# A change to a kernel

A Trainium2 kernel in raw Bass. Each change is traced through the code before it is run; then its result is given, and at the end why.

## The inputs

From the reference program:

~~~python
kernel_name = 'mk_hybrid_d2_jaxref_r8_2926e0'
~~~

The reference program's inputs, by name, type and shape:

~~~text
L0_attn_a_x: float32 [1, 2048, 128]
L0_attn_a_w_qkv: float32 [384, 128]
L0_attn_a_w_out: float32 [128, 128]
L0_attn_a_q_norm_w: float32 [8]
L0_attn_a_k_norm_w: float32 [8]
L0_attn_b_W_qk: float32 [128, 256]
L0_attn_b_b_qk: float32 [256]
L0_attn_b_W_v: float32 [128, 256]
L0_attn_b_b_v: float32 [256]
L0_attn_b_W_g: float32 [128, 256]
L0_attn_b_b_g: float32 [256]
L0_attn_b_W_o: float32 [256, 128]
L0_attn_b_b_o: float32 [128]
L0_ffn_Win: float32 [128, 64]
L0_ffn_bin_: float32 [64]
L0_ffn_W1: float32 [64, 16]
L0_ffn_b1: float32 [64, 16]
L0_ffn_W2: float32 [64, 16]
L0_ffn_b2: float32 [64]
L0_ffn_Wout: float32 [64, 128]
L0_ffn_bout: float32 [128]
L1_attn_a_W_qkv: float32 [384, 128]
L1_attn_a_W_out: float32 [128, 128]
L1_attn_b_time_decay: float32 [128]
L1_attn_b_time_first: float32 [128]
L1_attn_b_time_mix_k: float32 [1, 1, 128]
L1_attn_b_time_mix_v: float32 [1, 1, 128]
L1_attn_b_time_mix_r: float32 [1, 1, 128]
L1_attn_b_Wk: float32 [128, 128]
L1_attn_b_Wv: float32 [128, 128]
L1_attn_b_Wr: float32 [128, 128]
L1_attn_b_Wo: float32 [128, 128]
L1_ffn_ln1_w: float32 [128]
L1_ffn_ln1_b: float32 [128]
L1_ffn_ln2_w: float32 [128]
L1_ffn_ln2_b: float32 [128]
L1_ffn_conv_w: float32 [128, 1, 3]
L1_ffn_attn_w: float32 [128, 384]
L1_ffn_proj_w: float32 [128, 128]
L1_ffn_router_w: float32 [128, 4]
L1_ffn_expert_wv: float32 [4, 128, 1024]
L1_ffn_expert_proj: float32 [4, 512, 128]
~~~

## The kernel

This version passes the check below. Parts that the changes do not touch are left out, as marked.

~~~python
import numpy as np
import concourse.bass as bass
from concourse import mybir
from contextlib import ExitStack
F32 = mybir.dt.float32
BF16 = mybir.dt.bfloat16
ACT = mybir.ActivationFunctionType
ALU = mybir.AluOpType
AX = mybir.AxisListType
T, C, H = 2048, 128, 16
P = 128
NT = T // P
D = C // H
BANK = 512
QC = BANK // P
NQ = T // BANK
NEG = -1e30
PARTS = 3
KROWS = PARTS * PARTS * D
SHIFT = 2
VD = 16
HG = 4
# ... lines 23 to 28 left out
        self.sem, self.sent = sem, 0
    def at(self, n):
        return n + self.sent if self.sent else n
    def done(self, n):
        self.sent += n
class Kernel:
    def __init__(self, nc, ctx):
        self.nc, self.ctx, self.counters, self.count = nc, ctx, {}, 0
    def counter(self, name):
        if name not in self.counters:
            self.counters[name] = Counter(self.ctx.enter_context(self.nc.semaphore(name)))
        return self.counters[name]
    def sb(self, name, shape, dtype=F32, ctx=None):
        self.count += 1
        return (ctx or self.ctx).enter_context(self.nc.sbuf_tensor(f"{name}_{self.count}", shape, dtype))
    def ps(self, name, shape, ctx, dtype=F32):
        self.count += 1
        return ctx.enter_context(self.nc.psum_tensor(f"{name}_{self.count}", shape, dtype))
class Chain:
    def __init__(self, eng, counter):
        self.eng, self.counter, self.n = eng, counter, 0
    def __call__(self, ins):
        self.n += 1
        ins.then_inc(self.counter.sem, 1)
        self.eng.wait_ge(self.counter.sem, self.counter.at(self.n))
# ... lines 54 to 58 left out
def load_k(eng, tile, k_dram, g, parts, cols, sig):
    rows = k_dram.rearrange("(g h d) a t -> g (d a) h t", h=HG, d=D)
    for a in parts:
        eng.dma_start(tile[a * PARTS * D:(a + 1) * PARTS * D, :, cols], rows[g][:, :, cols]).then_inc(sig.sem, 16)
def load_q(eng, tile, q_dram, g, which, cols, sig):
    rows = q_dram.rearrange("(h d) a t -> h a d t", d=D)
    for h, a in which:
        at = slice(a * PARTS * D, (a + 1) * PARTS * D)
        eng.dma_start(tile[at, h, cols], bcast(rows[g * HG + h, a][:, cols], 1, PARTS)).then_inc(sig.sem, 16)
Q_ROWS = [(h, a) for a in range(PARTS) for h in range(HG)]
NROWS = PARTS + len(Q_ROWS)
FIRST_COLS, OTHER_COLS, ALL_COLS = slice(0, BANK), slice(BANK, T), slice(0, T)
# ... lines 71 to 76 stand in the diff
        maskf = k.sb("mask_f32", [P, P], F32, ctx)
        tp = k.ps("weight_t", [P, BANK], ctx)
        loaded, turned, kept = k.counter("loaded"), k.counter("weights_turned"), k.counter("weights_kept")
        plain = [
            (w["X"][:], d["x"].rearrange("o (t p) c -> p (o t) c", p=P)),
# ... lines 82 to 90 left out
        with nc.Block() as block:
            @block.sync
            def _(sp):
                with nc.allow_non_contiguous_dma(reason="per-channel vectors"):
                    for dst, src in plain:
                        sp.dma_start(dst, src).then_inc(loaded.sem, 16)
                sp.wait_ge(loaded.sem, loaded.at(16 * len(plain)))
# ... lines 98 to 104 left out
            def _(act):
                act.wait_ge(turned.sem, turned.at(1))
                nc.scalar.copy(w["wT"][:, 0:QC, :].rearrange("p a b -> p (a b)"), tp[:]).then_inc(kept.sem, 1)
# ... lines 108 to 116 left out
def rest_loads(d, w):
# ... lines 118 to 157 left out
        at = slice(half * M0, half * M0 + M0)
# ... lines 159 to 167 left out
def layer_norm(k, src, dst, ident, dst_t=None, affine=None, eps=1e-5):
    nc = k.nc
    with ExitStack() as ctx:
# ... lines 171 to 175 left out
        tp = k.ps("ln_t", [P, NQ, BANK], ctx)
        step, var_ready, std_ready, scale_ready = (k.counter("ln_" + n) for n in ("step", "var", "std", "scale"))
        names = ("dve", "act")
        rows, turned, kept = ([k.counter(f"ln_{what}_{n}") for n in names] for what in ("rows", "turned", "kept"))
# ... lines 180 to 242 left out
def transpose_stage(k, jobs, ident):
    nc = k.nc
    with ExitStack() as ctx:
        tp = k.ps("turn", [P, 4, BANK], ctx)
# ... lines 247 to 264 left out
def output_stage(k, w, pairs, x, turns=()):
    nc = k.nc
    with ExitStack() as ctx:
        src_t = [k.sb(f"turned{n}", [P, T], F32, ctx) for n in range(len(pairs))]
        tp = k.ps("turn", [P, 4, BANK], ctx)
# ... lines 270 to 315 left out
def project_stage(k, jobs, add_to=False):
    nc = k.nc
    with ExitStack() as ctx:
# ... lines 319 to 321 left out
        with nc.Block() as block:
            @block.tensor
            def _(pe):
                for n, ((chunks, dst, bias), i) in enumerate(units):
                    if n >= 8:
                        pe.wait_ge(kept.sem, kept.at(n - 7))
                    width = chunks[0][1].shape[-1]
# ... lines 329 to 333 left out
            def _(dve):
                for n, ((chunks, dst, bias), i) in enumerate(units):
                    width = chunks[0][1].shape[-1]
                    dve.wait_ge(ready.sem, ready.at(n + 1))
                    o = out[:, n % 8, 0:width]
# ... lines 339 to 343 left out
                        ins = nc.vector.tensor_copy(dst[:, i, :], o)
# ... lines 345 to 351 stand in the diff
    units = [(job, i) for i in range(NT) for job in jobs]
# ... lines 353 to 363 stand in the diff
        loaded = k.counter("loaded")
        projected, evacuated = k.counter("qkv_projected"), k.counter("qkv_evacuated")
        ready = [k.counter(f"qk_ready_{n}") for n in "qk"]
        rounded = [k.counter(f"part_rounded{a}") for a in range(2)]
# ... lines 368 to 375 stand in the diff
            tables = {n: (k.sb(f"cos_{n}", [P, NT, D], F32, ctx), k.sb(f"sin_{n}", [P, NT, D], F32, ctx)) for n in "qk"}
            sq = k.sb("qk_squared", [P, 2, QC, 2 * C], F32, ctx)
# ... lines 378 to 381 left out
        def tiles(c):
# ... lines 383 to 385 left out
        def wait_raw(eng, c):
            eng.wait_ge(evacuated.sem, evacuated.at(NU * c + NU))
# ... lines 388 to 395 left out
        def make_ready(eng, chain, s, c, tmp):
# ... lines 397 to 400 left out
            else:
                if c > 0:
                    eng.wait_ge(ready[s].sem, ready[s].at(c))
# ... lines 404 to 408 left out
        def normalise(eng, s, c):
            xs = x_of(s, c).rearrange("p t (h d) -> p t h d", d=D)
            eng.tensor_tensor(xs, xs, bcast(rms[:, c, :, s, :], 3, D), ALU.mult).then_inc(ready[s].sem, 1)
        with nc.Block() as block:
            @block.tensor
            def _(pe):
                def project(c):
                    for n in range(NU * c, NU * c + NU):
# ... lines 417 to 419 left out
                        width = chunks[0][1].shape[-1]
# ... lines 421 to 424 left out
                def turn(c):
                    for a in range(PARTS):
                        if c > 0:
                            pe.wait_ge(copied[a].sem, copied[a].at(c))
                        for s in range(2):
# ... lines 430 to 433 left out
                            for i in range(QC):
                                ins = nc.tensor.transpose(tp[a][:, s, i * P:(i + 1) * P], parts[:, c % 2, s, a, i, :], w["ident16"][:])
                        ins.then_inc(turned[a].sem, 1)
                for n in range(NQ + 2):
                    if n < NQ:
                        project(n)
                    if n >= 2:
# ... lines 441 to 447 stand in the diff
                    c = n - 1
                    if 0 <= c < NQ:
                        for s in range(2):
# ... lines 451 to 453 left out
                            nc.scalar.copy(parts[:, c % 2, s, 0], x_of(s, c)).then_inc(rounded[0].sem, 1)
                    if n < NQ and not biased:
                        for u in range(NU * n, NU * n + NU):
                            (_, dst, _), i = units[u]
                            act.wait_ge(projected.sem, projected.at(u + 1))
                            nc.scalar.copy(dst[:, i, :], out[u % BANKS][:, 0:dst.shape[-1]]).then_inc(evacuated.sem, 1)
                    if n < NQ and norm:
# ... lines 461 to 463 left out
                        nc.scalar.activation(sq[:, n % 2], qkv[:, tiles(n), 0:2 * C], ACT.Square).then_inc(squared.sem, 1)
                    if 0 <= c < NQ:
                        for s in range(2):
# ... lines 467 to 469 left out
                            nc.scalar.copy(parts[:, c % 2, s, 1], rest[:, c % 2, s]).then_inc(rounded[1].sem, 1)
# ... lines 471 to 476 left out
            def cut_rest(eng, ops, s, c):
                if 0 <= c < NQ:
                    eng.wait_ge(rounded[0].sem, rounded[0].at(2 * c + s + 1))
# ... lines 480 to 539 left out
            def _(sp):
                if rows:
                    pad_rows(sp, w, *rows, padded)
                with nc.allow_non_contiguous_dma(reason="per-channel vectors"):
                    for dst, src in loads:
                        sp.dma_start(dst, src).then_inc(loaded.sem, 16)
                for c in range(NQ):
                    for a in range(PARTS):
# ... lines 548 to 560 stand in the diff
        projected.done(len(units))
        evacuated.done(len(units))
        for a in range(2):
            ready[a].done(NQ)
            rounded[a].done(2 * NQ)
            left[a].done(2 * NQ)
# ... lines 567 to 574 stand in the diff
            weighted.done(1)
            for sig in (squared, ms_ready, rms_ready, inverted):
                sig.done(NQ)
UNITS = [(g, j if g % 2 == 0 else NQ - 1 - j) for g in range(NG) for j in range(NQ)]
LOAD_STEPS = 10
def attention_plan():
    steps = [(u, kt) for u, (_, j) in enumerate(UNITS) for kt in range(QC * (j + 1))]
# ... lines 582 to 584 left out
    for u, (_, j) in enumerate(UNITS):
# ... lines 586 to 595 left out
    ring, at = [], 0
# ... lines 597 to 615 left out
def attention_stage(k, w, v, parts_dram, first_rows, scale, y):
# ... lines 617 to 622 left out
    with ExitStack() as ctx:
# ... lines 624 to 633 left out
        ring = [k.ps(f"stat{n}", [P, BANK], ctx) for n in range(RBANKS)]
        sc = [k.ps(f"score{n}", [P, 2, BANK], ctx) for n in range(2)]
        acc = k.ps("pv", [P, BANK], ctx)
# ... lines 637 to 642 stand in the diff
        max_step, max_ready = k.counter("max_step"), k.counter("row_max_ready")
        scored, expd, pv_done = k.counter("scores_ready"), k.counter("probs_ready"), k.counter("pv_done")
        out_copied, cut = k.counter("pv_copied_out"), k.counter("probs_masked")
        v_cleared, v_ready, acc_cleared = k.counter("v_cleared"), k.counter("v_ready"), k.counter("acc_cleared")
        NL = NROWS * 16
        NPOOL = 5 * 16
        OWN = [n for n, item in enumerate(RING) if item[2] == "max" and item[4][2] == UNITS[item[3]][1]]
# ... lines 650 to 655 left out
        with nc.Block() as block:
            @block.sync
            def _(sp):
                def load_group(g):
                    if g >= GBUFS:
                        sp.wait_ge(scored.sem, scored.at(2 * LAST[(g - GBUFS + 1) * NQ - 1] + 2))
                        sp.dma_start(uq[g % GBUFS][KROWS:ROWS].rearrange("r h t -> r (h t)"), w["pad"][0].partition_broadcast(SHIFT)).then_inc(cleared[g % GBUFS].sem, 16)
                    load_k(sp, uk[g % GBUFS], parts_dram[1], g, range(PARTS), ALL_COLS, loaded[g % GBUFS])
                    load_q(sp, uq[g % GBUFS], parts_dram[0], g, Q_ROWS, ALL_COLS, loaded[g % GBUFS])
                def load_shift(u):
                    at = [n for n, item in enumerate(RING) if item[2] == "shift" and item[3] == u][0]
                    g, j = UNITS[u]
                    sp.wait_ge(stat_used.sem, stat_used.at(at + 1))
# ... lines 669 to 674 stand in the diff
                pad_rows(sp, w, uq[1], uk[1], padded[1])
                load_group(1)
# ... lines 677 to 681 left out
                    else:
                        load_group(what)
# ... lines 684 to 689 stand in the diff
                        pool.wait_ge(expd.sem, expd.at(2 * t + hp + 1))
                        tile = probs[:, (2 * t + hp) % PSLOTS, :, 0:P]
# ... lines 692 to 697 stand in the diff
                def copy_out(u):
                    act.wait_ge(pv_done.sem, pv_done.at(LAST[u] + 1))
                    if u >= 1:
                        at = [n for n, item in enumerate(RING) if item[2] == "out" and item[3] == u - 1][0]
                        act.wait_ge(stat_full.sem, stat_full.at(at + 1))
                    nc.scalar.copy(ot[:], acc[:]).then_inc(out_copied.sem, 1)
                for t in range(NS):
                    for hp in range(2):
# ... lines 706 to 709 left out
                        width = BANK - first_col(t)
                        nc.scalar.activation(probs[:, n % PSLOTS, :, 0:width], sc[hp][:, :, 0:width], ACT.Exp, scale=scale).then_inc(expd.sem, 1)
# ... lines 712 to 715 left out
            def _(pe):
                def max_unit(n, u, h, s, c):
                    g, j = UNITS[u]
                    b, at = g % GBUFS, j * BANK + s * P
                    own = c == j
                    width = (s + 1) * P if own else BANK
# ... lines 722 to 725 left out
                def shift_unit(n, u):
                    rows = SHIFT * HG * QC
                    nc.tensor.transpose(ring[n % RBANKS][0:rows, 0:P // 2].bitcast(BF16), mxb[:, u % 2, :], w["ident16"][:]).then_inc(stat_full.sem, 1)
# ... lines 729 to 804 left out
            def _(dve):
# ... lines 806 to 810 left out
                def max_unit(n, u, h, s, c):
# ... lines 812 to 814 left out
                    if c == j:
                        width = (s + 1) * P
# ... lines 817 to 833 left out
                def shift_unit(n, u):
                    if u >= 2:
                        dve.wait_ge(shift_in[u % 2].sem, shift_in[u % 2].at(HG * 16 * (u // 2)))
                    rows = mxt.shape[0]
# ... lines 838 to 855 left out
        for sig in padded:
# ... lines 857 to 861 left out
        for sig in shift_in:
# ... lines 863 to 872 left out
        for sig in (v_cleared, v_ready, acc_cleared):
# ... lines 874 to 941 left out
def chunk_stage(k, w, kk, v, q_t, k_t, width, keep, out, inner=True):
# ... lines 943 to 947 left out
    with ExitStack() as ctx:
# ... lines 949 to 967 left out
        with nc.Block() as block:
# ... lines 969 to 990 left out
            def _(pe):
# ... lines 992 to 1015 left out
                def finish(i, slot, first_two=False):
# ... lines 1017 to 1020 left out
                    if inner:
                        pe.wait_ge(pv_copied.sem, pv_copied.at(i + 1))
                        rows = w["ident"][:].rearrange("p (g e) -> p g e", e=32)[:, :, 0:width]
# ... lines 1024 to 1129 left out
def linear_features_stage(k, w, qkv, v9):
    nc = k.nc
    with ExitStack() as ctx:
# ... lines 1133 to 1137 left out
        with nc.Block() as block:
            @block.vector
            def _(dve):
# ... lines 1141 to 1143 left out
                for n in range(2):
                    dve.wait_ge(exped.sem, exped.at(n + 1))
                    part = qkv[:, :, n * C:(n + 1) * C]
# ... lines 1147 to 1150 left out
            def _(act):
                for n in range(2):
                    act.wait_ge(clipped.sem, clipped.at(n + 1))
                    part = low[:, :, n * C:(n + 1) * C]
# ... lines 1155 to 1173 left out
def linear_divide_stage(k, num, y):
    nc = k.nc
    with ExitStack() as ctx:
# ... lines 1177 to 1179 left out
        with nc.Block() as block:
            @block.vector
            def _(dve):
                chain = Chain(dve, step)
                n = num[:].rearrange("p t (h e) -> p t h e", e=D + 1)
                chain(nc.vector.tensor_scalar(den[:], n[:, :, :, D], 1e-6, None, ALU.max))
                chain(nc.vector.reciprocal(den[:], den[:]))
# ... lines 1187 to 1202 stand in the diff
    assert NV % DRING == 0
    OW = 32
    with ExitStack() as ctx:
        qm, km = (k.sb(f"head_{n}", [P, 2, T], BF16, ctx) for n in "qk")
# ... lines 1207 to 1211 left out
        a_ps = [k.ps(f"abs_act_ps{n}", [P, LONG], ctx) for n in range(2)]
        d_ps = [k.ps(f"abs_dve_ps{n}", [P, BANK], ctx) for n in range(DRING)]
        o_ps = k.ps("own_out_ps", [P, BANK], ctx)
        loaded = [k.counter(f"ret_rows_loaded{n}") for n in range(2)]
        a_full, a_used, d_full, d_used = (k.counter("abs_" + n) for n in ("act_full", "act_used", "dve_full", "dve_used"))
        v_ready, abs_ready = k.counter("ret_v_ready"), k.counter("own_abs_ready")
# ... lines 1218 to 1223 stand in the diff
        order = []
# ... lines 1225 to 1231 stand in the diff
            def _(sp):
                def body(h, par, first=False):
                    if not first:
                        sp.wait_ge(a_full.sem, a_full.at(h * NA - NA))
                        sp.wait_ge(d_full.sem, d_full.at(h * NV - NV))
                    for a in range(PARTS):
                        if first and a == PARTS - 1:
                            sp.wait_ge(q_padded.sem, q_padded.at(par + 1))
                            sp.wait_ge(k_padded.sem, k_padded.at(par + 1))
# ... lines 1241 to 1246 stand in the diff
                    for par in range(2):
                        body(2 * n + par, par)
            @block.gpsimd
            def _(pool):
                for par in range(2):
                    nc.gpsimd.memset(km[PADDED, par, :], 0.0).then_inc(k_padded.sem, 1)
                    pool.wait_ge(k_padded.sem, k_padded.at(par + 1))
                nc.gpsimd.memset(part[:], 0.0).then_inc(cleared.sem, 1)
# ... lines 1255 to 1263 left out
                def body(h, par, first=False):
                    if not first:
                        pool.wait_ge(o_ready.sem, o_ready.at(h - 1))
                    pool.wait_ge(d_used.sem, d_used.at(h * NV + ND))
                    nc.gpsimd.tensor_copy(vh[:, par, :, 0:VD], v[:, :, bass.ds(h * VD, VD)]).then_inc(v_ready.sem, 1)
# ... lines 1269 to 1276 left out
            def _(pe):
# ... lines 1278 to 1295 left out
                def body(h, turn, par, first=False, second=False):
                    pe.wait_ge(loaded[par].sem, loaded[par].at(turn * NL + NL))
                    for kind, n in order:
                        if kind == "a":
                            slot = (par * NA + n) % 2
                            if not first or n >= 2:
                                pe.wait_ge(a_used.sem, a_used.at(h * NA + (n - 1)))
                            i, at, width = ACTU[n]
# ... lines 1304 to 1308 left out
                        if not first or n >= DRING:
                            pe.wait_ge(d_used.sem, d_used.at(h * NV + (n + 1 - DRING)))
                        out = d_ps[n % DRING]
                        if n < ND:
                            for s in range(QC):
                                i = n * QC + s
# ... lines 1315 to 1322 stand in the diff
                        if n == TURN_AT and not first:
# ... lines 1324 to 1335 left out
            def _(act):
                act.wait_ge(cleared.sem, cleared.at(1))
                def copy_out(h):
# ... lines 1339 to 1341 left out
                    nc.scalar.copy(ot[:], o_ps[:]).then_inc(o_copied.sem, 1)
                def body(h, par, first=False):
                    for n, (i, at, width) in enumerate(ACTU):
                        if n == COPY_AT and not first:
# ... lines 1346 to 1352 stand in the diff
                    for par in range(2):
# ... lines 1354 to 1356 left out
            def _(dve):
                for par in range(2):
                    nc.vector.memset(qm[PADDED, par, :], 0.0).then_inc(q_padded.sem, 1)
                dve.wait_ge(cleared.sem, cleared.at(1))
                def take_out(h):
# ... lines 1362 to 1365 left out
                    nc.vector.tensor_copy(diag[:, bass.ds(h, 1), :], o[:, :, VD]).then_inc(o_used.sem, 1)
                def body(h, par, first=False, first_two=False):
                    for n in range(NV):
                        dve.wait_ge(d_full.sem, d_full.at(h * NV + (n + 1)))
                        if n < ND:
                            if n == 0 and not first_two:
                                dve.wait_ge(o_ready.sem, o_ready.at(h - 1))
                            nc.vector.tensor_tensor(sm[:, par, n * BANK:(n + 1) * BANK].rearrange("p (s t) -> p s t", t=P),
# ... lines 1374 to 1383 stand in the diff
                body(1, 1, first_two=True)
# ... lines 1385 to 1388 left out
        for par in range(2):
# ... lines 1390 to 1394 left out
        a_used.done(NA * H)
        d_full.done(NV * H)
        d_used.done(NV * H)
        v_ready.done(H)
        abs_ready.done(H)
        o_ready.done(H)
# ... lines 1401 to 1411 stand in the diff
        counts = []
        with nc.Block() as block:
            @block.scalar
            def _(act):
                nc.scalar.activation(sq[:], ret[:], ACT.Square).then_inc(squared.sem, 1)
                act.wait_ge(ms_ready.sem, ms_ready.at(1))
                nc.scalar.sqrt(ms[:], ms[:]).then_inc(std_ready.sem, 1)
            @block.gpsimd
            def _(pool):
                nc.gpsimd.tensor_tensor(gate[:], gate[:], ret[:], ALU.mult).then_inc(gated.sem, 1)
                nc.gpsimd.tensor_tensor(x[:], x[:], bcast(w["b_o"][:], 1, NT), ALU.add).then_inc(biased.sem, 1)
            @block.vector
# ... lines 1424 to 1431 stand in the diff
                chain(nc.vector.tensor_reduce(ms[:], sq[:].rearrange("p t (h v) -> p t h v", v=VD), AX.X, ALU.add))
                chain(nc.vector.scalar_tensor_tensor(ms[:], ms[:], 1.0 / VD, den[:], ALU.mult, ALU.mult))
                chain(nc.vector.tensor_tensor(ms[:], ms[:], den[:], ALU.mult))
                nc.vector.tensor_scalar(ms[:], ms[:], eps, None, ALU.add).then_inc(ms_ready.sem, 1)
                dve.wait_ge(std_ready.sem, std_ready.at(1))
                chain(nc.vector.reciprocal(ms[:], ms[:]))
                chain(nc.vector.tensor_tensor(ms[:], ms[:], den[:], ALU.mult))
                dve.wait_ge(gated.sem, gated.at(1))
                gv = gate[:].rearrange("p t (h v) -> p t h v", v=VD)
                chain(nc.vector.tensor_tensor(gv, gv, bcast(ms[:], 3, VD), ALU.mult))
                counts.append(chain.n)
        step.done(counts[0])
        for s in (squared, ms_ready, std_ready, gated, biased):
            s.done(1)
def rwkv_stage(k, w, xn_t, out_t):
    nc = k.nc
    with ExitStack() as ctx:
# ... lines 1449 to 1456 left out
        add = k.sb("new_factor", [P, T], F32, ctx)
# ... lines 1458 to 1460 left out
        ps = k.ps("kvr_ps", [P, 4, BANK], ctx)
# ... lines 1462 to 1520 left out
                        nc.tensor.matmul(ps[:, u % 4, :], w["wT"][:, 8 + n, :], xm[:, n, q * BANK:(q + 1) * BANK],
                                         start=True, stop=True).then_inc(fed.sem, 1)
            @block.scalar
            def _(act):
                nc.scalar.activation(wneg[:], w["decay"][:], ACT.Exp).then_inc(w_ready.sem, 1)
# ... lines 1526 to 1553 left out
        for sig in (max_ready, den_ready, num_ready, add_ready):
# ... lines 1555 to 1570 left out
def experts_stage(k, w, h_t, y, x):
    nc = k.nc
    NF = DFF // P
    with ExitStack() as ctx:
# ... lines 1575 to 1578 left out
        gate = k.sb("gate", [P, 4, BANK], F32, ctx)
# ... lines 1580 to 1587 left out
        with nc.Block() as block:
# ... lines 1589 to 1632 left out
            def _(dve):
# ... lines 1634 to 1653 left out
                def body(n, first=False):
                    for e in range(E):
                        for f in range(NF):
# ... lines 1657 to 1661 left out
                            nc.vector.tensor_tensor(hid[:, e % 2, f, :], vp[g % 2][:], gate[:, g % 4, :], ALU.mult).then_inc(hid_ready.sem, 1)
# ... lines 1663 to 1677 left out
def store_stage(k, x, out):
    nc = k.nc
    stored = k.counter("stored")
    with nc.Block() as block:
        @block.sync
        def _(sp):
            sp.dma_start(out.rearrange("o (t p) c -> p (o t) c", p=P), x[:]).then_inc(stored.sem, 16)
            sp.wait_ge(stored.sem, stored.at(16))
# ... lines 1686 to 1691 stand in the diff
    output_stage(k, w, [(y, wo)], x, turns)
def spline_layer(k, w, x):
    with ExitStack() as ctx:
        xn = k.sb("xn", [P, NT, C], F32, ctx)
        xn_t = k.sb("xn_t", [P, T], F32, ctx)
        layer_norm(k, x, xn, w["ident"], xn_t)
        spline_ffn_stage(k, w, xn_t, x)
def retention_layer(k, w, x, parts_dram):
# ... lines 1700 to 1720 stand in the diff
        xn_t = k.sb("xn_t", [P, T], F32, ctx)
        with ExitStack() as inner:
            xn = k.sb("xn", [P, NT, C], F32, inner)
            layer_norm(k, x, xn, w["ident"], xn_t)
        with ExitStack() as inner:
            qkv = k.sb("lin_qkv", [P, NT, 3 * C], F32, inner)
# ... lines 1727 to 1735 left out
def rwkv_layer(k, w, x):
    with ExitStack() as ctx:
        xn_t = k.sb("xn_t", [P, T], F32, ctx)
        out_t = k.sb("rwkv_t", [P, T], F32, ctx)
        with ExitStack() as inner:
            xn = k.sb("xn", [P, NT, C], F32, inner)
            layer_norm(k, x, xn, w["ident"], xn_t)
        rwkv_stage(k, w, xn_t, out_t)
        project_stage(k, [([(out_t, w["wT"][:, 11, :])], x, None)], add_to=True)
def conv_moe_layer(k, w, x, parts_dram):
    nc = k.nc
    with ExitStack() as ctx:
        y = k.sb("moe_y", [P, NT, C], F32, ctx)
# ... lines 1749 to 1755 stand in the diff
                    h = k.sb("ln1", [P, NT, C], F32, norm)
# ... lines 1757 to 1763 stand in the diff
            h_t = k.sb("ln2_t", [P, T], F32, inner)
            layer_norm(k, y, h, w["ident"], h_t, affine=(w["ln2_w"], w["ln2_b"]))
            experts_stage(k, w, h_t, y, x)
def build(nc, d, out):
    ctx = ExitStack()
    with ctx:
        k = Kernel(nc, ctx)
        w = {name: k.sb(name, shape, dtype) for name, shape, dtype in [
# ... lines 1772 to 1782 left out
            ("conv_w", [P, 3], F32), ("attn_w", [P, 3 * C], F32), ("proj_w", [P, C], F32), ("router", [P, E], F32),
            ("expert_wv", [P, E, 2 * DFF], F32), ("expert_proj", [P, E, DFF // P, C], F32)]}
        parts_dram = [nc.dram_tensor(f"{n}_parts", (C, PARTS, T), BF16, kind="Internal").ap() for n in "qk"]
        x = w["X"]
        w["pad"] = d["c_pad"].bitcast(BF16)
# ... lines 1788 to 1800 stand in the diff
        retention_layer(k, w, x, parts_dram)
        spline_layer(k, w, x)
        linear_layer(k, w, x)
        conv_moe_layer(k, w, x, parts_dram)
        rwkv_layer(k, w, x)
        conv_moe_layer(k, w, x, parts_dram)
        store_stage(k, x, out)
def shape_constants():
# ... lines 1809 to 1812 left out
    def tiles(a):
# ... lines 1814 to 1849 left out
~~~

## The check

Each version is built for the chip and then run in the instruction-level simulator with its race detector on. The run must end, and the outputs must be finite and agree with the reference within bounds. A version can fail by a data race, a semaphore race, a deadlock, NaN or inf, wrong values, a read of memory that it has not written, or a refusal by the build. The simulator fills memory that was never written with NaN and refuses most reads of bytes that still belong to an earlier tile.

## Change 1, to the kernel above

~~~diff
--- before.py
+++ after.py
@@ -71,6 +71,11 @@
 def pad_rows(eng, w, q_tile, k_tile, sig):
     for n, tile in enumerate((q_tile, k_tile)):
         eng.dma_start(tile[KROWS:P].rearrange("r h t -> r (h t)"), w["pad"][n].partition_broadcast(P - KROWS)).then_inc(sig.sem, 16)
+def parts_stored(k):
+    return [k.counter(f"parts_stored{c}") for c in range(NQ)]
+def wait_parts(eng, stored):
+    for sig in stored:
+        eng.wait_ge(sig.sem, sig.at(0))
 def load_stage(k, d, w):
     nc = k.nc
     with ExitStack() as ctx:
@@ -345,7 +350,7 @@
                     ins.then_inc(kept.sem, 1)
         ready.done(len(units))
         kept.done(len(units))
-def qkv_stage(k, w, jobs, qkv, parts_dram, mode, loads=(), rows=None):
+def qkv_stage(k, w, jobs, qkv, parts_dram, mode, turned_sb, loads=(), rows=None):
     nc = k.nc
     half = D // 2
     BANKS = 4
@@ -353,11 +358,11 @@
     NU = len(jobs) * QC
     norm = mode == "norm"
     biased = jobs[0][2] is not None
+    ROWS_AFTER = [slice(0, 3), slice(3, 7), slice(7, 9), slice(9, len(Q_ROWS))]
     act_copies = (0, 1, 2) if mode == "decay" else (0, 2)
     with ExitStack() as ctx:
         parts = k.sb("parts", [P, 2, 2, PARTS, QC, C], BF16, ctx)
         rest = k.sb("parts_rest", [P, 2, 2, QC, C], F32, ctx)
-        turned_sb = k.sb("parts_t", [P, 2, PARTS, T], BF16, ctx)
         work = k.sb("rope_work", [P, 2, QC, C], F32, ctx)
         out = [k.ps(f"project{n}", [P, BANK], ctx) for n in range(BANKS)]
         tp = [k.ps(f"parts_turn{a}", [P, 2, BANK], ctx, BF16) for a in range(PARTS)]
@@ -368,8 +373,8 @@
         left = [k.counter(f"part_left_{n}") for n in "qk"]
         turned = [k.counter(f"part_turned{a}") for a in range(PARTS)]
         copied = [k.counter(f"part_copied{a}") for a in range(PARTS)]
-        stored, step_v, step_p = k.counter("parts_stored"), k.counter("qk_step_dve"), k.counter("qk_step_pool")
-        stored_first = k.counter("first_parts_stored")
+        step_v, step_p = k.counter("qk_step_dve"), k.counter("qk_step_pool")
+        stored = parts_stored(k)
         begun, padded = k.counter("first_block_loaded"), k.counter("rows_padded0")
         tables = {n: (w["cos"], w["sin"]) for n in "qk"}
         if norm:
@@ -441,7 +446,9 @@
                         turn(n - 2)
             def copy_out(eng, copy, a, c):
                 eng.wait_ge(turned[a].sem, turned[a].at(c + 1))
-                copy(turned_sb[:, :, a, c * BANK:(c + 1) * BANK], tp[a][:]).then_inc(copied[a].sem, 1)
+                if c >= 2:
+                    eng.wait_ge(stored[c - 2].sem, stored[c - 2].at(2 * 16))
+                copy(turned_sb[:, c % 2, :, a, :], tp[a][:]).then_inc(copied[a].sem, 1)
             @block.scalar
             def _(act):
                 for n in range(NQ + 2):
@@ -548,13 +555,12 @@
                         sp.wait_ge(copied[a].sem, copied[a].at(c + 1))
                     cols = slice(c * BANK, (c + 1) * BANK)
                     for s in range(2):
-                        sp.dma_start(parts_dram[s][:, :, cols], turned_sb[:, s, :, cols]).then_inc((stored if c else stored_first).sem, 16)
-                    if c == 0:
-                        sp.wait_ge(stored_first.sem, stored_first.at(16 * 2))
-                        if rows:
-                            load_k(sp, rows[1], parts_dram[1], 0, range(PARTS), cols, begun)
-                            load_q(sp, rows[0], parts_dram[0], 0, Q_ROWS, cols, begun)
-                sp.wait_ge(stored.sem, stored.at(16 * 2 * (NQ - 1)))
+                        sp.dma_start(parts_dram[s][:, :, cols], turned_sb[:, c % 2, s]).then_inc(stored[c].sem, 16)
+                    if rows:
+                        if c == 0:
+                            sp.wait_ge(stored[0].sem, stored[0].at(2 * 16))
+                            load_k(sp, rows[1], parts_dram[1], 0, range(PARTS), FIRST_COLS, begun)
+                        load_q(sp, rows[0], parts_dram[0], 0, Q_ROWS[ROWS_AFTER[c]], FIRST_COLS, begun)
                 if loads:
                     sp.wait_ge(loaded.sem, loaded.at(16 * len(loads)))
         loaded.done(16 * len(loads))
@@ -567,8 +573,8 @@
         for a in range(PARTS):
             turned[a].done(NQ)
             copied[a].done(NQ)
-        stored_first.done(16 * 2)
-        stored.done(16 * 2 * (NQ - 1))
+        for sig in stored:
+            sig.done(2 * 16)
         step_v.done(counts[0])
         step_p.done(counts[1])
         if norm:
@@ -637,6 +643,7 @@
         loaded, begun = [k.counter(f"group_loaded{b}") for b in range(GBUFS)], k.counter("first_block_loaded")
         cleared = [k.counter(f"shift_rows_cleared{b}") for b in range(GBUFS)]
         by_pool = k.counter("rows_loaded_by_pool")
+        stored = parts_stored(k)
         padded = [k.counter(f"rows_padded{b}") for b in range(GBUFS)]
         shift_in = [k.counter(f"shift_rows_loaded{n}") for n in range(2)]
         stat_full, stat_used = k.counter("stat_bank_full"), k.counter("stat_bank_used")
@@ -669,6 +676,7 @@
                     for h in range(HG):
                         rows = uq[g % GBUFS][KROWS:ROWS, h, j * BANK:(j + 1) * BANK].rearrange("n (i q) -> n i q", q=P)
                         sp.dma_start(rows, mxt[h * SHIFT * QC:(h + 1) * SHIFT * QC, u % 2, :]).then_inc(shift_in[u % 2].sem, 16)
+                wait_parts(sp, stored)
                 load_k(sp, uk[0], parts_dram[1], 0, range(PARTS), OTHER_COLS, loaded[0])
                 load_q(sp, uq[0], parts_dram[0], 0, Q_ROWS[0:2], OTHER_COLS, loaded[0])
                 load_shift(0)
@@ -684,6 +692,7 @@
             @block.gpsimd
             def _(pool):
                 nc.gpsimd.memset(v9[:], 1.0).then_inc(v_cleared.sem, 1)
+                wait_parts(pool, stored)
                 load_q(pool, uq[0], parts_dram[0], 0, Q_ROWS[7:], OTHER_COLS, by_pool)
                 for n, t in enumerate(DIAG):
                     for hp in range(2):
@@ -692,6 +701,7 @@
                         nc.gpsimd.affine_select(tile, tile, [[0, 2], [1, P]], ALU.is_ge, 0.0, base=0, channel_multiplier=-1).then_inc(cut.sem, 1)
             @block.scalar
             def _(act):
+                wait_parts(act, stored)
                 load_q(act, uq[0], parts_dram[0], 0, Q_ROWS[2:7], OTHER_COLS, loaded[0])
                 act.wait_ge(v_cleared.sem, v_cleared.at(1))
                 nc.scalar.copy(v9[:, :, :, 0:D], v[:, :, 2 * C:3 * C].rearrange("p t (h d) -> p t h d", d=D)).then_inc(v_ready.sem, 1)
@@ -1187,16 +1197,21 @@
                 chain(nc.vector.tensor_tensor(y.rearrange("p t (h d) -> p t h d", d=D), n[:, :, :, 0:D], bcast(den[:], 3, D), ALU.mult))
                 counts.append(chain.n)
         step.done(counts[0])
-def retention_heads_stage(k, w, v, parts_dram, part, diag, ret):
+LONG = 2 * BANK
+DVE_ROWS = [(i, range(i) if i < 6 else range(LONG // P, i)) for i in [*range(1, 6), *range(LONG // P + 1, NT)]]
+GRANULES = [(i, t) for i, ts in DVE_ROWS for t in ts]
+def retention_heads_stage(k, w, v, parts_dram, part, gpart, diag, ret):
     nc = k.nc
-    LONG = 2 * BANK
-    ACTU = [(i, 0, min(i * P, LONG)) for i in range(5, NT)]
+    ACTU = [(i, 0, min(i * P, LONG)) for i in range(6, NT)]
     DVEU = []
-    for i in range(1, NT):
-        at = 0 if i < 5 else LONG
-        while at < i * P:
-            DVEU.append((i, at, min(BANK, i * P - at)))
-            at += BANK
+    for at in range(0, len(GRANULES), QC):
+        runs = []
+        for s, (i, t) in enumerate(GRANULES[at:at + QC]):
+            if runs and runs[-1][0] == i:
+                runs[-1][3] += 1
+            else:
+                runs.append([i, t, s, 1])
+        DVEU.append((at, len(GRANULES[at:at + QC]), runs))
     ND = NT // QC
     NA, NV = len(ACTU), ND + len(DVEU)
     DRING = 3
@@ -1218,6 +1233,7 @@
         o_ready, o_used, cleared = k.counter("own_out_ready"), k.counter("own_out_used"), k.counter("abs_cleared")
         o_copied, o_turned = k.counter("own_out_copied"), k.counter("own_out_turned")
         q_padded, k_padded = k.counter("ret_q_padded"), k.counter("ret_k_padded")
+        stored = parts_stored(k)
         PADDED = slice(64, P)
         NL = 2 * PARTS * 16
         q_rows, k_rows = (parts_dram[s].rearrange("(h d) a t -> h a d t", d=D) for s in range(2))
@@ -1225,7 +1241,7 @@
         for n in range(NV):
             order += [("a", m) for m in range(n * NA // NV, (n + 1) * NA // NV)]
             order.append(("d", n))
-        PV_AT, TURN_AT, READ_AT = 8, 14, 16
+        PV_AT, TURN_AT, READ_AT = 7, 12, 14
         COPY_AT = (PV_AT + NQ) * NA // NV
         with nc.Block() as block:
             @block.sync
@@ -1241,6 +1257,7 @@
                         at = slice(a * PARTS * D, (a + 1) * PARTS * D)
                         sp.dma_start(qm[at, par, :], bcast(q_rows[h, a], 0, PARTS)).then_inc(loaded[par].sem, 16)
                         sp.dma_start(km[at, par, :], k_rows[h]).then_inc(loaded[par].sem, 16)
+                wait_parts(sp, stored)
                 body(0, 0, first=True)
                 body(1, 1, first=True)
                 with sp.Fori(1, H // 2) as n:
@@ -1315,8 +1332,9 @@
                                 ins = nc.tensor.matmul(out[:, s * P:(s + 1) * P], km[:, par, i * P:(i + 1) * P],
                                                        qm[:, par, i * P:(i + 1) * P], start=True, stop=True)
                         else:
-                            i, at, width = DVEU[n - ND]
-                            ins = nc.tensor.matmul(out[:, 0:width], qm[:, par, i * P:(i + 1) * P], km[:, par, at:at + width], start=True, stop=True)
+                            for i, t, s, tiles in DVEU[n - ND][2]:
+                                ins = nc.tensor.matmul(out[:, s * P:(s + tiles) * P], qm[:, par, i * P:(i + 1) * P],
+                                                       km[:, par, t * P:(t + tiles) * P], start=True, stop=True)
                         ins.then_inc(d_full.sem, 1)
                         if PV_AT <= n < PV_AT + NQ and not first:
                             own_out(h - 1, 1 - par, n - PV_AT, first=second)
@@ -1346,7 +1364,7 @@
                             copy_out(h - 1)
                         act.wait_ge(a_full.sem, a_full.at(h * NA + (n + 1)))
                         ps = a_ps[(par * NA + n) % 2][:, 0:width]
-                        nc.scalar.activation(ps, ps, ACT.Abs, accum_out=part[:, bass.ds(h, 1), i, 0:1]).then_inc(a_used.sem, 1)
+                        nc.scalar.activation(ps, ps, ACT.Abs, accum_out=part[:, bass.ds(h, 1), i:i + 1]).then_inc(a_used.sem, 1)
                 body(0, 0, first=True)
                 body(1, 1)
                 with act.Fori(1, H // 2) as m:
@@ -1374,10 +1392,9 @@
                                                     d_ps[n % DRING][:].rearrange("p (s t) -> p s t", t=P), bcast(w["keep_kq"][:], 1, QC),
                                                     ALU.mult).then_inc(d_used.sem, 1)
                         else:
-                            i, at, width = DVEU[n - ND]
-                            slot = 1 + (at // BANK) % 2
-                            nc.vector.tensor_reduce(part[:, bass.ds(h, 1), i, slot:slot + 1], d_ps[n % DRING][:, 0:width], AX.X, ALU.add,
-                                                    apply_absolute_value=True).then_inc(d_used.sem, 1)
+                            at, tiles, _ = DVEU[n - ND]
+                            nc.vector.tensor_reduce(gpart[:, bass.ds(h, 1), at:at + tiles], d_ps[n % DRING][:, 0:tiles * P].rearrange("p (g t) -> p g t", t=P),
+                                                    AX.X, ALU.add, apply_absolute_value=True).then_inc(d_used.sem, 1)
                         if n == READ_AT and not first:
                             take_out(h - 1)
                 body(0, 0, first=True, first_two=True)
@@ -1401,11 +1418,12 @@
         o_copied.done(H)
         o_turned.done(H)
         o_used.done(2 * H)
-def retention_norm_stage(k, w, part, diag, ret, gate, x):
+def retention_norm_stage(k, w, part, gpart, diag, ret, gate, x):
     nc = k.nc
     eps = float(np.finfo(np.float32).eps)
     with ExitStack() as ctx:
         den = k.sb("ret_den", [P, NT, H], F32, ctx)
+        own = k.sb("ret_granule_sum", [P, H, NT], F32, ctx)
         sq = k.sb("ret_sq", [P, NT, H * VD], F32, ctx)
         ms = k.sb("ret_ms", [P, NT, H], F32, ctx)
         step, squared, ms_ready, std_ready, gated, biased = (k.counter("ret_" + n) for n in ("step", "squared", "ms", "std", "gated", "biased"))
@@ -1424,8 +1442,14 @@
             def _(dve):
                 chain = Chain(dve, step)
                 by_head = den[:].rearrange("p t h -> p h t")
-                chain(nc.vector.tensor_reduce(by_head, part[:], AX.X, ALU.add))
-                chain(nc.vector.tensor_tensor(by_head, by_head, diag[:], ALU.add))
+                chain(nc.vector.memset(own[:], 0.0))
+                at = 0
+                for i, ts in DVE_ROWS:
+                    ins = nc.vector.tensor_reduce(own[:, :, i], gpart[:, :, at:at + len(ts)], AX.X, ALU.add)
+                    at += len(ts)
+                chain(ins)
+                chain(nc.vector.tensor_tensor(part[:], part[:], diag[:], ALU.add))
+                chain(nc.vector.tensor_tensor(by_head, part[:], own[:], ALU.add))
                 chain(nc.vector.tensor_scalar(den[:], den[:], 1.0, 50000.0, ALU.max, ALU.min))
                 chain(nc.vector.reciprocal(den[:], den[:]))
                 dve.wait_ge(squared.sem, squared.at(1))
@@ -1686,6 +1710,8 @@
     stored.done(16)
 def first_group_rows(k, ctx):
     return [k.sb(f"first_group_{what}", [P, HG, T], BF16, ctx) for what in "qk"]
+def turned_parts(k, ctx):
+    return k.sb("parts_t", [P, 2, 2, PARTS, BANK], BF16, ctx)
 def softmax_layer(k, w, qkv, wo, parts_dram, rows, x, turns=()):
     y = qkv[:, :, 0:C]
     attention_stage(k, w, qkv, parts_dram, rows, float(D) ** -0.5, y)
@@ -1700,21 +1726,23 @@
     with ExitStack() as ctx:
         qkv = k.sb("ret_qkv", [P, NT, BANK], F32, ctx)
         gate = k.sb("ret_gate", [P, NT, H * VD], F32, ctx)
+        parts_t = turned_parts(k, ctx)
         with ExitStack() as inner:
             xn = k.sb("xn", [P, NT, C], F32, inner)
             xn_t = k.sb("xn_t", [P, T], F32, inner)
             layer_norm(k, x, xn, w["ident"], xn_t)
             jobs = [([(xn_t, w["w_qkv_r"][:])], qkv, w["b_qkv_r"][:]), ([(xn_t, w["w_g"][:])], gate, w["b_g"][:])]
-            qkv_stage(k, w, jobs, qkv, parts_dram, "decay")
-        part = k.sb("abs_part", [P, H, NT, 3], F32, ctx)
+            qkv_stage(k, w, jobs, qkv, parts_dram, "decay", parts_t)
+        part = k.sb("abs_part", [P, H, NT], F32, ctx)
+        gpart = k.sb("abs_granule", [P, H, len(GRANULES)], F32, ctx)
         diag = k.sb("abs_diag", [P, H, NT], F32, ctx)
         ret = k.sb("ret_out", [P, NT, H * VD], F32, ctx)
         with ExitStack() as inner:
             q_t = k.sb("ret_q_t", [P, T], F32, inner)
             transpose_stage(k, [(qkv[:, :, 0:C], q_t)], w["ident"])
             chunk_stage(k, w, qkv[:, :, C:2 * C], qkv[:, :, 2 * C:], q_t, None, VD, w["bd16"][:], ret, inner=False)
-        retention_heads_stage(k, w, qkv[:, :, 2 * C:], parts_dram, part, diag, ret)
-        retention_norm_stage(k, w, part, diag, ret, gate, x)
+        retention_heads_stage(k, w, qkv[:, :, 2 * C:], parts_dram, part, gpart, diag, ret)
+        retention_norm_stage(k, w, part, gpart, diag, ret, gate, x)
         output_stage(k, w, [(gate[:, :, b * C:(b + 1) * C], w["w_o_r"][:, b, :]) for b in range(2)], x)
 def linear_layer(k, w, x):
     with ExitStack() as ctx:
@@ -1749,7 +1777,7 @@
         layer_norm(k, x, y, w["ident"])
         with ExitStack() as inner:
             qkv = k.sb("qkv", [P, NT, 3 * C], F32, inner)
-            rows = first_group_rows(k, inner)
+            rows, parts_t = first_group_rows(k, inner), turned_parts(k, inner)
             with ExitStack() as first:
                 hc_t = k.sb("conv_t", [P, T], F32, first)
                 with ExitStack() as norm:
@@ -1757,7 +1785,7 @@
                     h_t = k.sb("ln1_t", [P, T], F32, norm)
                     layer_norm(k, y, h, w["ident"], h_t, affine=(w["ln1_w"], w["ln1_b"]))
                     conv_stage(k, w, h_t, hc_t)
-                qkv_stage(k, w, [([(hc_t, w["attn_w"][:])], qkv, None)], qkv, parts_dram, "rope", rows=rows)
+                qkv_stage(k, w, [([(hc_t, w["attn_w"][:])], qkv, None)], qkv, parts_dram, "rope", parts_t, rows=rows)
             softmax_layer(k, w, qkv, w["proj_w"][:], parts_dram, rows, y)
         with ExitStack() as inner:
             h = k.sb("ln2", [P, NT, C], F32, inner)
@@ -1788,13 +1816,13 @@
         with ExitStack() as inner:
             w["raw"] = k.sb("raw_weights", [P, 12, C], F32, inner)
             qkv = k.sb("qkv", [P, NT, 3 * C], F32, inner)
-            rows = first_group_rows(k, inner)
+            rows, parts_t = first_group_rows(k, inner), turned_parts(k, inner)
             with ExitStack() as first:
                 xn = k.sb("xn", [P, NT, C], F32, first)
                 xn_t = k.sb("xn_t", [P, T], F32, first)
                 load_stage(k, d, w)
                 layer_norm(k, x, xn, w["ident"], xn_t)
-                qkv_stage(k, w, [([(xn_t, w["wT"][:, 0:3, :].rearrange("p b c -> p (b c)"))], qkv, None)], qkv, parts_dram, "norm", rest_loads(d, w), rows)
+                qkv_stage(k, w, [([(xn_t, w["wT"][:, 0:3, :].rearrange("p b c -> p (b c)"))], qkv, None)], qkv, parts_dram, "norm", parts_t, rest_loads(d, w), rows)
             turns = [(w["raw"][:, b:b + QC, :], w["wT"][:, b:b + QC, :].rearrange("p a b -> p (a b)")) for b in (QC, 2 * QC)]
             softmax_layer(k, w, qkv, w["wT"][:, 3, :], parts_dram, rows, x, turns)
         spline_layer(k, w, x)
~~~

### Trace

1. Hunks in order.
 - `parts_stored`/`wait_parts`: four counters `parts_stored0..3`, waited at `sig.at(0)`.
 - `qkv_stage`: takes `turned_sb` as a parameter, adds `ROWS_AFTER`, and drops `stored_first` and the single `stored`. `copy_out` uses slot `c % 2` and a wait on `stored[c - 2]`. The sync queue stores from the slot, spreads the q row loads over c, and no longer waits for all stores. The `done` calls follow suit.
 - `attention_stage`: `wait_parts` on sync, gpsimd and scalar.
 - `retention_heads_stage`: `ACTU` starts at 6, `DVEU` becomes groups of four 128-column granules, `gpart` is added, `part` loses its last dim, and `PV_AT, TURN_AT, READ_AT` become 7, 12, 14. `wait_parts` is added on sync.
 - `retention_norm_stage`: adds `own`, per-row reduces and two adds.
 - Layers: `turned_parts` allocates `[P, 2, 2, PARTS, BANK]` in the caller's context, and the three printed calls change.

2. Shapes of the ring. `turned_sb[:, c % 2, :, a, :]` is [128, 2, 512], and `tp[a][:]` is [128, 2, 512]. The store source `turned_sb[:, c % 2, s]` is [128, 3, 512], and `parts_dram[s][:, :, cols]` is [128, 3, 512]. Both agree.

3. Can a copy overwrite a slot still being stored? For c=0 and c=1 the slots are 0 and 1, with no wait and fresh bytes. For c=2, slot 0: `wait_ge(stored[0].sem, stored[0].at(2 * 16))`. Two DMAs (s=0,1) each add 16 to `stored[0]` and nothing else does, so 32 means both landed. The Trainium skill, on why a DMA increments by 16, says only the full count shows landing and warns against a semaphore shared by DMAs where a partial sum satisfies a wait. Here the wait is for the whole sum. For c=3, slot 1, the same holds with `stored[1]`. No reuse hazard.

4. Does that wait make a cycle? Store 0 is issued after `copied[a].at(1)` for all a, and those copies carry no store wait. Copy 2 waits on store 0, and store 2 on copy 2. In the loop over c, sync waits only on `copied` and, at c=0, on `stored[0]`, which needs only DMAs already issued. The chain only moves forward in c.

5. Row loads. `Q_ROWS` has 12 entries; slices 0:3, 3:7, 7:9, 9:12 give 3+4+2+3 = 12, with 3 k loads: 15*16 = 240 = NROWS*16 on `begun`, the old total. Every one reads `FIRST_COLS`, written by store 0, and sync has waited for 32 on `stored[0]` before the first. The stores for c=1..3 write columns 512 on, disjoint from those reads.

6. Who waits for stores 1..3 after the stage? `sig.done(2 * 16)` sets `sent` to 32, so `at(0)` = 32 in attention, 64 after the second use, and so on. In attention, sync waits before `load_k(sp, uk[0] ...)`, gpsimd before its `load_q`, scalar before its `load_q`. `load_group(1)` and later groups follow on sync. In retention heads, sync waits before `body(0, 0, first=True)`, which holds its only reads of `parts_dram`. Every DRAM reader named is behind a full wait.

7. Do the source bytes outlive the DMAs? `parts_t` belongs to `inner` in the softmax layers, which also encloses `softmax_layer`, and to the retention `ctx`, which encloses `retention_heads_stage`. `first` closing frees `parts`, `rest` and `xn`, not the ring. The stores therefore never read freed space.

8. Semaphore reuse: the second `qkv_stage` adds to `stored[0]` only after earlier waits at 32 passed in an intervening stage. Two counters net are added, against the 256 on the core, of which some are reserved; the total is in left-out lines, so it cannot be formed.

9. Retention counts. `DVE_ROWS`: rows 1..5 give 1+2+3+4+5 = 15 granules; rows 9..15 from t=8 give 1+...+7 = 28; total 43. `DVEU` has 11 entries, the last with 3 tiles. ND=4, NV=15, and `NV % DRING == 0` holds. `ACTU` is i=6..15, NA=10. Coverage: rows 1..5 by DVE; 6, 7, 8 wholly by ACT (768, 896, 1024 columns); 9..15 ACT 0..1023 and DVE the rest. No tile is missed or doubled.

10. Slots: `(par * NA + n) % 2` with NA=10 is n%2, and ten units per head keep the alternation across heads. `a_used` at h*10 + n-1 covers the unit two before. `d_ps[n % 3]` continues across heads since 15 is a multiple of 3.

11. Matmuls. Group 0 is (1,0),(2,0),(2,1),(3,0): runs [1,0,0,1], [2,0,1,2], [3,0,3,1]. They write columns 0:128, 128:384, 384:512. Several `start=True` writes share a bank; does clearing bits damage neighbours? The Trainium skill's PSUM page says only the bits clear, not data, and none of these columns accumulates. The increment sits on the last matmul, and matmuls complete in program order. A middle group, at=12: (5,2),(5,3),(5,4),(9,8) yields runs of 3 and 1. The last, at=40: (15,13..15-1) starts at granule 40, since row 15 spans 36..42, so t=12,13,14, one run of 3, width 384.

12. Reduce: input [128, 4, 128] (3 at the end), output `gpart[:, h, at:at+tiles]` of as many elements. The unit dim in the output is of the same sort the earlier [P,1,1] output against a [P,width] input had. Over eleven groups, indices 0..42 are all written, so `gpart` needs no memset.

13. Schedule of o_ps. PE runs `own_out` after d7..d10. ACT units issued before that: 11*10//15 = 7, so 0..6. `COPY_AT` = 11*10//15 = 7: ACT reaches it having consumed 0..6, all issued. PE unit 7 needs `a_used` 6 of this head, available. TURN at d12 waits for the copy, which needs `o_ready`; a-unit 8 comes at n=13, after the turn. DVE reaches `READ_AT` = 14, the last trip since NV=15, so `take_out` still runs, and d14 is issued after the turn. PE's next head d0 needs used count 13, before the read. No cycle in the printed order; the bodies of `own_out` and the tails are left out.

14. Norm stage. `chain(memset)` completes before the reduces. Twelve reduces write distinct `own[:, :, i]`; `at` advances 1,2,3,4,5,1..7 to 43. Only the last has an increment: can an earlier column be stale when read? VectorE is strict FIFO and, per the skill, the next op waits for the pipe to empty; the semaphore on the last reduce plus an intervening add follow. Columns 0, 6, 7, 8 stay zero. `part` is [P,H,NT], memset by gpsimd before ACT writes rows 6..15, so rows 0..5 add zero. The sum lands in `by_head`, [P,H,NT].

15. Space. The ring takes 2*2*3*512*2 = 12288 B against 24576 before, but now also lives in attention, where it is 12 KiB more. In retention `part` falls 3072 to 1024 and `gpart` adds 2752. The attention total is not formable from printed lines.

16. Weighing: no fault met. The riskiest new access is the parts read in attention without the old stage-end wait, closed by `eng.wait_ge(sig.sem, sig.at(0))` on all three issuing queues. The residue is unseen space and semaphore totals. A pass is expected.

Verdict before the run: it passes the check (chance of passing: 87 in 100).

### Result

The version passed the check. It also gave the right result on a Trainium2 chip.

## Why change 1 passed

A near version failed with a data race:

~~~text
RaceCondition: Single-core race (core 0)
WRITE(v_ones_78) without proper synchronization with prior op READ(parts_t_59) that updates parts_stored to 32, but this WRITE only waited on parts_stored >= 0. The prior op is SDMA packets on HWDGE queue of SP (qSPDynamicHW) engines 0,1,2,3,4,5,6,7,8,9,10,11,12,13,14,15 (#78 on engine 0).
Prior Instruction I-715 :  SP DMACopy out=[dt.bfloat16@k_parts_set+512:[[2048, 384], [1, 1], [1, 512]]] in=[dt.bfloat16@parts_t_59_set+6656:[[12288, 128], [2048, 3], [1, 512]]] queue=qSPDynamicHW mode=Copy oob_is_err=True cce_op=AluOpType.bypass single_packet=False ant_dge_precooked=False  update:S[parts_stored]+=16
[cut]
~~~

From that version to this one (the hunks that bear on the fault; 11 others are left out):

~~~diff
--- before.py
+++ after.py
@@ -346,5 +351,5 @@
         ready.done(len(units))
         kept.done(len(units))
-def qkv_stage(k, w, jobs, qkv, parts_dram, mode, loads=(), rows=None):
+def qkv_stage(k, w, jobs, qkv, parts_dram, mode, turned_sb, loads=(), rows=None):
     nc = k.nc
     half = D // 2
@@ -354,9 +359,9 @@
     norm = mode == "norm"
     biased = jobs[0][2] is not None
+    ROWS_AFTER = [slice(0, 3), slice(3, 7), slice(7, 9), slice(9, len(Q_ROWS))]
     act_copies = (0, 1, 2) if mode == "decay" else (0, 2)
     with ExitStack() as ctx:
         parts = k.sb("parts", [P, 2, 2, PARTS, QC, C], BF16, ctx)
         rest = k.sb("parts_rest", [P, 2, 2, QC, C], F32, ctx)
-        turned_sb = k.sb("parts_t", [P, 2, PARTS, T], BF16, ctx)
         work = k.sb("rope_work", [P, 2, QC, C], F32, ctx)
         out = [k.ps(f"project{n}", [P, BANK], ctx) for n in range(BANKS)]
@@ -1704,4 +1711,6 @@
 def first_group_rows(k, ctx):
     return [k.sb(f"first_group_{what}", [P, HG, T], BF16, ctx) for what in "qk"]
+def turned_parts(k, ctx):
+    return k.sb("parts_t", [P, 2, 2, PARTS, BANK], BF16, ctx)
 def softmax_layer(k, w, qkv, wo, parts_dram, rows, x, turns=()):
     y = qkv[:, :, 0:C]
@@ -1718,4 +1727,5 @@
         qkv = k.sb("ret_qkv", [P, NT, BANK], F32, ctx)
         gate = k.sb("ret_gate", [P, NT, H * VD], F32, ctx)
+        parts_t = turned_parts(k, ctx)
         with ExitStack() as inner:
             xn = k.sb("xn", [P, NT, C], F32, inner)
@@ -1723,5 +1733,5 @@
             layer_norm(k, x, xn, w["ident"], xn_t)
             jobs = [([(xn_t, w["w_qkv_r"][:])], qkv, w["b_qkv_r"][:]), ([(xn_t, w["w_g"][:])], gate, w["b_g"][:])]
-            qkv_stage(k, w, jobs, qkv, parts_dram, "decay")
+            qkv_stage(k, w, jobs, qkv, parts_dram, "decay", parts_t)
         part = k.sb("abs_part", [P, H, NT], F32, ctx)
         gpart = k.sb("abs_granule", [P, H, len(GRANULES)], F32, ctx)
@@ -1768,5 +1778,5 @@
         with ExitStack() as inner:
             qkv = k.sb("qkv", [P, NT, 3 * C], F32, inner)
-            rows = first_group_rows(k, inner)
+            rows, parts_t = first_group_rows(k, inner), turned_parts(k, inner)
             with ExitStack() as first:
                 hc_t = k.sb("conv_t", [P, T], F32, first)
@@ -1776,5 +1786,5 @@
                     layer_norm(k, y, h, w["ident"], h_t, affine=(w["ln1_w"], w["ln1_b"]))
                     conv_stage(k, w, h_t, hc_t)
-                qkv_stage(k, w, [([(hc_t, w["attn_w"][:])], qkv, None)], qkv, parts_dram, "rope", rows=rows)
+                qkv_stage(k, w, [([(hc_t, w["attn_w"][:])], qkv, None)], qkv, parts_dram, "rope", parts_t, rows=rows)
             softmax_layer(k, w, qkv, w["proj_w"][:], parts_dram, rows, y)
         with ExitStack() as inner:
@@ -1807,5 +1817,5 @@
             w["raw"] = k.sb("raw_weights", [P, 12, C], F32, inner)
             qkv = k.sb("qkv", [P, NT, 3 * C], F32, inner)
-            rows = first_group_rows(k, inner)
+            rows, parts_t = first_group_rows(k, inner), turned_parts(k, inner)
             with ExitStack() as first:
                 xn = k.sb("xn", [P, NT, C], F32, first)
@@ -1813,5 +1823,5 @@
                 load_stage(k, d, w)
                 layer_norm(k, x, xn, w["ident"], xn_t)
-                qkv_stage(k, w, [([(xn_t, w["wT"][:, 0:3, :].rearrange("p b c -> p (b c)"))], qkv, None)], qkv, parts_dram, "norm", rest_loads(d, w), rows)
+                qkv_stage(k, w, [([(xn_t, w["wT"][:, 0:3, :].rearrange("p b c -> p (b c)"))], qkv, None)], qkv, parts_dram, "norm", parts_t, rest_loads(d, w), rows)
             turns = [(w["raw"][:, b:b + QC, :], w["wT"][:, b:b + QC, :].rearrange("p a b -> p (a b)")) for b in (QC, 2 * QC)]
             softmax_layer(k, w, qkv, w["wT"][:, 3, :], parts_dram, rows, x, turns)
~~~

Dropping the wait at the end of `qkv_stage` lets stores be in flight when the stage closes, still reading `parts_t`: chunks 2 and 3 in this version, since the copies of chunks 2 and 3 wait for stores 0 and 1, and chunk 1 as well in the near version, as its message shows. The most fragile point is the lifetime of those source bytes. The near version allocated `turned_sb = k.sb("parts_t", ...)` in the stage's own context, so its space was free for the next stage.

Its message names DMA I-715, which reads `parts_t_59` and writes `k_parts` at column 512: chunk 1, the k side. The racing WRITE is to `v_ones_78` and had waited only on `parts_stored` >= 0. That is likely `nc.gpsimd.memset(v9[:], 1.0)`, which stands before gpsimd's wait in this version; the near version's attention stage is not printed.

Here `turned_parts` allocates the ring in the caller's context (`rows, parts_t = first_group_rows(k, inner), turned_parts(k, inner)`, and `ctx` in `retention_layer`). It stays allocated through the stage whose `wait_parts` sees all four counters full. The memset therefore no longer lands on bytes being read.

Reuse inside the half-size ring is closed by `stored[c - 2].at(2 * 16)`: the two DMAs on that counter must both finish. The lifetime rule comes from the message and the code. That only the full count means landed is the skill's DMA page.

The trace in hindsight. The forecast was right. Step 7 decided it: `parts_t` outlives the stores. Step 16 instead ranks first "the parts read in attention", closed by the waits on the three queues. Those waits alone do not close the lifetime risk, since a write that stands before them, such as the memset of `v9`, is not held by them.

One false phrase, in step 11: "(15,13..15-1)". Granule 40 is (15,12), and the last run is t=12,13,14, as that step then says. Another, in step 7: `parts` and `rest` belong to the context of `qkv_stage` and are freed when that stage ends, not when `first` closes; the conclusion about the ring stands.

Step 14 leans partly on the pipe emptying. The skill's VectorE page says this does not make a same-engine read safe; the semaphore on the last reduce and the add before `own` is read carry it.

Steps 8, 13 and 15 left semaphore totals, `own_out` and the attention space open. The passing run settles them for this version.

To carry over. When a stage-end wait for DMAs is moved into a later stage, check that the DMAs' SBUF source stays allocated until that wait. Look for writes in the later stage that stand before the wait and could reuse those bytes.
